# A change to a kernel

A Trainium2 kernel in Tile. Each change is traced through the code before it is run; then its result is given, and at the end why.

## The inputs

The reference program's inputs, by name, type and shape:

~~~text
x: float32 [1250, 768]
src: int32 [20000]
dst: int32 [20000]
edge_weight1: float32 [20000, 1]
L0_gnn_W_ah: float32 [768, 768]
L0_gnn_b_ah: float32 [768]
L0_gnn_W0: float32 [768, 768]
L0_gnn_a_src0: float32 [4, 192]
L0_gnn_a_dst0: float32 [4, 192]
L0_gnn_b0: float32 [768]
L0_gnn_W1: float32 [768, 768]
L0_gnn_a_src1: float32 [4, 192]
L0_gnn_a_dst1: float32 [4, 192]
L0_gnn_b1: float32 [768]
L0_gnn_W2: float32 [768, 768]
L0_gnn_a_src2: float32 [4, 192]
L0_gnn_a_dst2: float32 [4, 192]
L0_gnn_b2: float32 [768]
L0_gnn_W_out: float32 [2304, 768]
L0_gnn_b_out: float32 [768]
L0_mix_W_qkv: float32 [2304, 768]
L0_mix_W_proj: float32 [768, 768]
L0_mix_b_proj: float32 [768]
L0_ffn_Wd: float32 [64, 768]
L0_ffn_Wg: float32 [4, 64]
L0_ffn_We: float32 [4, 64, 64]
L0_ffn_be: float32 [4, 64]
L0_ffn_Wu: float32 [768, 64]
L0_ffn_gamma: float32 [768]
~~~

## The kernel

This version passes the check below. Parts that the changes do not touch are left out, as marked.

~~~python
from contextlib import ExitStack
import concourse.bass as bass
import concourse.tile as tile
from concourse import mybir
from concourse.masks import make_identity
from concourse._compat import with_exitstack
F32 = mybir.dt.float32
F32R = mybir.dt.float32r
F16 = mybir.dt.float16
BF = mybir.dt.bfloat16
I32 = mybir.dt.int32
AF = mybir.ActivationFunctionType
ALU = mybir.AluOpType
AX = mybir.AxisListType
PSUM = bass.MemoryType.PSUM
DRAM = bass.MemoryType.DRAM
N = 1250
D = 768
KC = 6
NT = 10
P = 128
H = 4
C = 192
CP1 = 193
E = 20000
EP = 125
EG = 160
EB = 4
NTAB = 3
TABF = 3060
NEG = -1e30
HSC = 16384.0
GATE = (0, 0)
EDGE0 = 20.0
EDGEB = 10.2
CHT = [(0, 384), (384, 384), (768, 482)]
CH3 = [(0, 418), (418, 416), (834, 416)]
def rows(t):
    return min(P, N - t * P)
def bcast(ap, parts):
    return bass.AP(tensor=ap.tensor, offset=ap.offset, ap=[[0, parts]] + [list(x) for x in ap.ap])
@with_exitstack
def gps_block(ctx, tc, x, src, dst, W_ah, b_ah, W0, as0, ad0, b0, W1, as1, ad1, b1, W2, as2, ad2, b2,
              W_out, b_out, WqkvT, WprojT, b_proj, WdT, WgT, WeT, be, WuT, gamma, out):
    nc = tc.nc
    V, S, G, T = nc.vector, nc.scalar, nc.gpsimd, nc.tensor
    Ws = [W0, W1, W2]
    a_s = [as0, as1, as2]
    a_d = [ad0, ad1, ad2]
    bs = [b0, b1, b2]
    cp = ctx.enter_context(tc.tile_pool(name="cp", bufs=1))
    dr = ctx.enter_context(tc.tile_pool(name="dr", bufs=1, space=DRAM))
    wp = ctx.enter_context(tc.tile_pool(name="wp", bufs=2))
    wr = ctx.enter_context(tc.tile_pool(name="wr", bufs=1))
    tabs = [dr.tile([4, P, TABF], F32, name=f"tab{i}") for i in range(NTAB)]
    keyD = dr.tile([2, EG, EP], F16, name="keyD")
    maskD = dr.tile([NT, P, N], BF, name="maskD")
    LD = dr.tile([N, N], F32, name="LD")
    x1D = dr.tile([D, N], F32, name="x1D")
    accD = dr.tile([N, D + 16], F32, name="accD")[:, 0:D]
    gacD = dr.tile([N, D], F32, name="gacD")
    rowD = dr.tile([24, N], F32, name="rowD")
    uvD = dr.tile([3, 8, N], F32, name="uvD")
    hD = [dr.tile([N, H, 2, CP1], F16, name=f"hD{l}") for l in range(3)]
    ident = cp.tile([P, P], F32, name="ident")
    make_identity(nc, ident)
    identb = cp.tile([P, P], BF, name="identb")
    V.tensor_copy(identb, ident)
    ones = cp.tile([P, P], F32, name="ones")
    V.memset(ones, 1.0)
    epsc = cp.tile([P, 1], F32, name="epsc")
    V.memset(epsc, 1e-5)
    bahc = cp.tile([P, KC], F32, name="bahc")
    bcol = cp.tile([P, 3, KC], F32, name="bcol")
    bout = cp.tile([P, D], F32, name="bout")
    wa = cp.tile([P, KC, 24], F32, name="wa")
    ssq = cp.tile([P, 12], F32, name="ssq")
    V.memset(ssq, 0.0)
    asd = cp.tile([P, NT, 24], F32, name="asd")
    V.memset(asd, 0.0)
    asd8 = cp.tile([P, NT, 24], F32, name="asd8")
    asd2 = cp.tile([P, NT, 24], F32, name="asd2")
    hsc = cp.tile([P, 3], F32, name="hsc")
    hisc = cp.tile([P, 3], F32, name="hisc")
    self_ = cp.tile([6, 3, P], F32, name="self")
    G.memset(self_, 1.0)
    G.affine_select(out=self_, in_=self_, compare_op=ALU.is_ge, fill=0.0, base=0,
                    pattern=[[128, 3], [1, P]], channel_multiplier=-64)
    G.affine_select(out=self_, in_=self_, compare_op=ALU.is_ge, fill=0.0, base=63,
                    pattern=[[-128, 3], [-1, P]], channel_multiplier=64)
    sel = cp.tile([6, 3, P], F32R, name="sel")
    V.tensor_copy(sel, self_)
    class Weights:
        def __init__(self, ap, c):
            self.c = c
            raw = wr.tile([P, 2304], F32, name="wraw", tag="wraw")
            self.raw = raw
            self.r3 = raw.rearrange("p (c o) -> p c o", c=c)
            nc.sync.dma_start(self.r3, ap)
        def split(self, parts=1, pool=False):
            hi = wp.tile([P, 2304], F32R, name="whi", tag="whi")
            lo = wp.tile([P, 2304], F32R, name="wlo", tag="wlo")
            w = 2304 // parts
            for i in range(parts):
                s_ = slice(i * w, (i + 1) * w)
                S.activation(hi[:, s_], self.raw[:, s_], AF.Copy)
                (G if pool else V).tensor_sub(lo[:, s_], self.raw[:, s_], hi[:, s_])
            self.hi = hi.rearrange("p (c o) -> p c o", c=self.c)
            self.lo = lo.rearrange("p (c o) -> p c o", c=self.c)
            return self
    def wview(W, o0, n):
        return W.rearrange("(c p) o -> p c o", p=P)[:, :, o0:o0 + n]
    def mm3(ps, pairs):
        k = len(pairs)
        for i, (ah, al, bh, bl) in enumerate(pairs):
            T.matmul(ps, ah, bh, start=(i == 0), stop=False)
            T.matmul(ps, ah, bl, start=False, stop=False)
            T.matmul(ps, al, bh, start=False, stop=(i == k - 1))
    class Side:
        def __init__(self):
            self.now = 0.0
            self.credit = 0.0
            self.q = []
        def add(self, gen, after=0.0):
            self.q.append((after, gen))
        def tick(self, pe, own=0.0):
            self.now += pe
            self.credit = min(self.credit + pe - own, 6.0)
            while self.credit > 0 and self.q:
                for i, (after, gen) in enumerate(self.q):
                    if after <= self.now:
                        break
                else:
                    break
                try:
                    r = next(gen)
                    if isinstance(r, tuple):
                        self.q[i] = (r[0], gen)
                    else:
                        self.credit -= r
                except StopIteration:
                    self.q.pop(i)
        def finish(self):
            for _, gen in self.q:
                for _ in gen:
                    pass
            self.q = []
    side = Side()
    es = ExitStack()
    ep = es.enter_context(tc.tile_pool(name="ep", bufs=1, side="right"))
    ep2 = es.enter_context(tc.tile_pool(name="ep2", bufs=3, side="right"))
    pp = ExitStack()
    psm = pp.enter_context(tc.tile_pool(name="psm", bufs=3, space=PSUM))
    pss = pp.enter_context(tc.tile_pool(name="pss", bufs=3, space=PSUM))
    pst = pp.enter_context(tc.tile_pool(name="pst", bufs=2, space=PSUM))
    pa = ExitStack()
    io = pa.enter_context(tc.tile_pool(name="io", bufs=2))
    ap1 = pa.enter_context(tc.tile_pool(name="ap1", bufs=1))
    xh = ap1.tile([P, KC, N], F32R, name="xh")
    xl = ap1.tile([P, KC, N], F32R, name="xl")
    kvbd = ap1.tile([P, KC, P], F32, name="kvbd")
    kse = ap1.tile([P, KC, 6], F32, name="kse")
    kvs = ExitStack()
    kv1 = kvs.enter_context(tc.tile_pool(name="kv1", bufs=1))
    ln1 = kvs.enter_context(tc.tile_pool(name="ln1", bufs=1))
    ln2 = kvs.enter_context(tc.tile_pool(name="ln2", bufs=2))
    lnx = kvs.enter_context(tc.tile_pool(name="lnx", bufs=10))
    def mmtile(name="mm"):
        return psm.tile([P, 512], F32, name=name, tag="mm")
    def sptile(name="sp"):
        return pss.tile([P, 512], F32, name=name, tag="sp")
    def trtile():
        return pst.tile([P, 4, P], F32, name="tr", tag="tr")
    def transp3(src_t, n, c0):
        ps = trtile()
        for c in range(3):
            T.transpose(ps[:, c, :n], src_t[:n, (c0 + c) * P:(c0 + c + 1) * P], ident[:n, :n])
        return ps[:, 0:3, :n]
    srci = ep.tile([EP, EG], I32, name="srci")
    dsti = ep.tile([EP, EG], I32, name="dsti")
    nc.scalar.dma_start(srci, src.rearrange("(p g) -> p g", p=EP))
    nc.scalar.dma_start(dsti, dst.rearrange("(p g) -> p g", p=EP))
    srcf = ep.tile([EP, EG], F32, name="srcf")
    dstf = ep.tile([EP, EG], F32, name="dstf")
    V.tensor_copy(srcf, srci)
    V.tensor_copy(dstf, dsti)
    for i, f in enumerate((srcf, dstf)):
        pk = trtile()
        T.transpose(pk[:, 0, :EP], f[:, 0:P], ident[:EP, :EP])
        T.transpose(pk[:EG - P, 1, :EP], f[:, P:EG], ident[:EP, :EP])
        kT = ep.tile([P, 2, EP], F16, name=f"kT{i}")
# ... lines 192 to 196 left out
    def load_x(t):
        n = rows(t)
        xts[t] = lnx.tile([P, D], F32, name="xt", tag="xt")
        nc.sync.dma_start(xts[t][:n], x[t * P:t * P + n, :])
    for t in range(2):
        load_x(t)
    wk0 = Weights(wview(WqkvT, D, 384), KC)
    for t in range(2, NT):
        load_x(t)
    zt = ep.tile([P, TABF // 4], F32, name="zt")
    G.memset(zt, 0.0)
    zt4 = bass.AP(tensor=zt.tensor, offset=zt.offset, ap=[list(zt.ap[0]), [0, 4], list(zt.ap[1])])
    def zero_table(i, t):
        G.tensor_copy(zt[0:1, 0:1], mvs[0:1, t, 0:1])
        G.memset(zt[0:1, 0:1], 0.0)
        for q in range(4):
            nc.sync.dma_start(tabs[i][q].rearrange("p (a f) -> p a f", a=4), zt4)
    mvs = ln1.tile([P, NT, 2], F32, name="mvs")
    V.memset(mvs, 1.0)
    rsd = ln1.tile([P, NT], F32, name="rsd")
    S.activation(rsd[:, 0:1], epsc, AF.Sqrt)
    def ln_stats(t0, t1):
        for t in range(t0, t1):
            n = rows(t)
            st = ln2.tile([P, 2, 6], F32, name="bnst", tag="bnst")
            V.bn_stats(st[:n, 0], xts[t][:n, 0:384])
            V.bn_stats(st[:n, 1], xts[t][:n, 384:768])
            V.bn_aggr(mvs[:n, t], st[:n])
        S.activation(rsd[:, t0:t1], mvs[:, t0:t1, 1], AF.Sqrt, bias=epsc)
        V.reciprocal(rsd[:, t0:t1], rsd[:, t0:t1])
    def ln_apply(t):
        n = rows(t)
        xn = ln2.tile([P, D], F32, name="xn", tag="xn")
        V.tensor_scalar(xn[:n], xts[t][:n], mvs[:n, t, 0:1], rsd[:n, t:t + 1], op0=ALU.subtract, op1=ALU.mult)
        for c0 in (0, 3):
            ps = transp3(xn, n, c0)
            S.activation(xh[:, c0:c0 + 3, t * P:t * P + n], ps, AF.Copy)
            V.tensor_sub(xl[:, c0:c0 + 3, t * P:t * P + n], ps, xh[:, c0:c0 + 3, t * P:t * P + n])
    ln_stats(0, 2)
    ln_apply(0)
    wk0.split(3)
    ln_apply(1)
    ln_stats(2, 5)
    zero_table(0, 4)
    key = ep.tile([EP, EG], F32, name="key")
    V.scalar_tensor_tensor(key, srcf, float(N), dstf, op0=ALU.mult, op1=ALU.add)
    kw = ep.tile([2, EP], F16, name="kw")
    V.memset(kw, 1.0)
    V.memset(kw[0:1], float(N))
    tri = ep.tile([P, P], F32, name="tri")
    G.memset(tri, 1.0)
    G.affine_select(out=tri, in_=tri, compare_op=ALU.is_ge, fill=257.0, base=0,
                    pattern=[[1, P]], channel_multiplier=-1)
    dmi = ep.tile([EP, 1], I32, name="dmi")
    G.iota(dmi, pattern=[[0, 1]], base=N * N, channel_multiplier=1)
    dmy = ep.tile([EP, 1], F32, name="dmy")
    V.tensor_copy(dmy, dmi)
    enc = ep.tile([EP, EG], F32, name="enc")
    idxf = ep.tile([EP, EG], F32, name="idxf")
    idx = ep.tile([EP, EG], I32, name="idx")
    bef = ep.tile([EP, EG], F32, name="bef")
    scr = ep.tile([EP, EP], BF, name="scr")
    tod = ep.tile([EP, EG], F32, name="tod")
    V.tensor_scalar(tod, key, -1.0, dmy, op0=ALU.mult, op1=ALU.add)
    tflat = [t.rearrange("q p (f o) -> (q p f) o", o=1) for t in tabs]
    def edges():
        kr = None
        for b in range(EG // EB):
            if b % 5 == 0:
                kr = ep2.tile([2, 5 * EB, EP], F16, name="kr")
                nc.sync.dma_start(kr, keyD[:, b * EB:(b + 5) * EB, :])
            pk = sptile("pk")
            kb = pk[:EP, :EB * EP].rearrange("p (g e) -> p g e", g=EB)
            T.matmul(kb, kw, kr[:, (b % 5) * EB:(b % 5 + 1) * EB, :], start=True, stop=True)
            for g in range(EB):
                gg = b * EB + g
                V.scalar_tensor_tensor(scr, kb[:, g], key[:, gg:gg + 1], tri[:EP, :EP], op0=ALU.is_equal,
                                       op1=ALU.mult, accum_out=enc[:, gg:gg + 1])
            if b % 2 == 0:
                continue
            sl = slice((b - 1) * EB, (b + 1) * EB)
            V.tensor_scalar(bef[:, sl], enc[:, sl], 256.0, None, op0=ALU.is_ge)
            V.tensor_mul(idxf[:, sl], tod[:, sl], bef[:, sl])
            V.tensor_add(idxf[:, sl], idxf[:, sl], key[:, sl])
            V.tensor_copy(idx[:, sl], idxf[:, sl])
            for gg in range((b - 1) * EB, (b + 1) * EB):
                G.indirect_dma_start(out=tflat[gg % NTAB],
                                     out_offset=bass.IndirectOffsetOnAxis(ap=idx[:, gg:gg + 1], axis=0),
                                     in_=enc[:, gg:gg + 1], in_offset=None, compute_op=ALU.add)
            yield 3.0
    ln_stats(5, NT)
    for i in (1, 2):
# ... lines 289 to 291 left out
    kt = kv1.tile([P, NT, 384], F32, name="kt")
    vtp = [kv1.tile([P, 3, 129], F32, name=f"vt{i}") for i in range(3)]
    for i in range(3):
        G.memset(vtp[i][:, :, 128:129], 1.0)
    side.now = 12.0
    def k_group(t, w):
        n = rows(t)
        sl = slice(t * P, t * P + n)
        pk = mmtile()
        mm3(pk[:n, :384], [(xh[:, c, sl], xl[:, c, sl], w.hi[:, c], w.lo[:, c]) for c in range(KC)])
        S.activation(kt[:n, t], pk[:n, :384], AF.Relu, scale=-1.0)
        S.activation(kt[:n, t], kt[:n, t], AF.Exp, scale=-1.0)
        side.tick(2.9, 0.5)
        V.scalar_tensor_tensor(kt[:n, t], pk[:n, :384], 1.0, kt[:n, t], op0=ALU.add, op1=ALU.max)
    def kv_group(t, vt, kv3):
        n = rows(t)
        for q in range(3):
            T.matmul(kv3[:, q], kt[:n, t, q * P:(q + 1) * P], vt[:n, q], start=(t == 0 and q == 0),
                     stop=(t == NT - 1 and q == 2), skip_group_check=True)
    def v_groups(w, nxt):
        kvp = sptile("kvp")
        kv3 = kvp[:, :387].rearrange("p (a e) -> p a e", a=3)
        vts = {}
        for t in range(NT):
            n = rows(t)
            sl = slice(t * P, t * P + n)
            pv = mmtile()
            mm3(pv[:n, :384], [(xh[:, c, sl], xl[:, c, sl], w.hi[:, c], w.lo[:, c]) for c in range(KC)])
            vts[t] = vtp[t % 3]
            S.activation(vts[t][:n, :, :128], pv[:n, :384].rearrange("p (a e) -> p a e", a=3), AF.Copy)
            if t:
                kv_group(t - 1, vts.pop(t - 1), kv3)
            if t == 3:
                nxt.split()
            side.tick(3.6, 0.1)
        return lambda: kv_group(NT - 1, vts.pop(NT - 1), kv3), kv3
    def kv_done(half, kv3):
        V.tensor_copy(kvbd[0:64, half * 3:half * 3 + 3, 0:64], kv3[0:64, :, 0:64])
        V.tensor_copy(kvbd[64:128, half * 3:half * 3 + 3, 64:128], kv3[64:128, :, 64:128])
        for q in range(3):
            V.tensor_copy(kse[0:64, half * 3 + q, 2 * q:2 * q + 1], kv3[0:64, q, 128:129])
            V.tensor_copy(kse[64:128, half * 3 + q, 2 * q + 1:2 * q + 2], kv3[64:128, q, 128:129])
    side.add(edges())
    for t in range(NT):
        if t == 0:
            wv0 = Weights(wview(WqkvT, 2 * D, 384), KC)
        k_group(t, wk0)
        if t + 2 < NT:
            ln_apply(t + 2)
        if t == 7:
            wv0.split()
    wk1 = Weights(wview(WqkvT, D + 384, 384), KC)
    last_kv, kv3 = v_groups(wv0, wk1)
    wv1 = Weights(wview(WqkvT, 2 * D + 384, 384), KC)
    for t in range(NT):
        k_group(t, wk1)
# ... lines 348 to 360 left out
    x1p = x1s.enter_context(tc.tile_pool(name="x1p", bufs=2))
    x1q = x1s.enter_context(tc.tile_pool(name="x1q", bufs=1))
    xfw = x1s.enter_context(tc.tile_pool(name="xfw", bufs=4))
    ms = ExitStack()
    mp2 = ms.enter_context(tc.tile_pool(name="mp2", bufs=2, side="right"))
    mp4 = ms.enter_context(tc.tile_pool(name="mp4", bufs=4, side="right"))
# ... lines 367 to 371 left out
    gid = cp.tile([P, P], F32, name="gid")
    def tables():
        cnts = {}
        for j in range(NT + 3):
            if j < NT:
                n = rows(j)
                cnt = mp4.tile([P, N], F32, name="cnt", tag="cnt")
# ... lines 379 to 390 left out
            ng = mp2.tile([P, N], BF, name="ng", tag="ng")
# ... lines 392 to 395 left out
            mst = mp2.tile([P, NT, P], BF, name="mst", tag="mst")
            for t0, t1 in ((0, 5), (5, 9), (9, 10)):
                pt = pst.tile([P, 8, P], BF, name="trb", tag="tr")
# ... lines 399 to 408 left out
    def attention_prep():
        yield from tables()
        ms.close()
        for l in range(3):
            yield from maxima(l)
    abs_ = {}
    raws = {}
    for l in range(3):
        for sd, a in enumerate((a_s[l], a_d[l])):
            abs_[l, sd] = x1q.tile([P, D], F32, name=f"ab{l}{sd}")
            nc.sync.dma_start(abs_[l, sd], bcast(a.rearrange("h c -> (h c)"), P))
    def fold_load(c):
        for l in range(3):
            raws[l, c] = xfw.tile([P, D], F32, name="xfw", tag="xfw")
            nc.sync.dma_start(raws[l, c], Ws[l][c * P:(c + 1) * P, :])
    def fold_vectors(c):
        for l in range(3):
            w = raws.pop((l, c))
            for sd in range(2):
                for h in range(H):
                    col = l * 8 + sd * 4 + h
                    asc = xfw.tile([P, C], BF, name="asc", tag="asc")
                    V.tensor_tensor_reduce(asc, w[:, h * C:(h + 1) * C], abs_[l, sd][:, h * C:(h + 1) * C],
                                           op0=ALU.mult, op1=ALU.add, scale=1.0, scalar=0.0,
                                           accum_out=wa[:, c, col:col + 1])
    fold_load(0)
    pr = [sptile(f"pr{i}") for i in range(3)]
    wh1 = Weights(wview(W_ah, 384, 384), KC)
    wq0 = None
    rows_todo = []
    for ct in range(KC):
        w = (wh0, wh1)[ct // 3]
        cc = ct % 3
        x1 = x1p.tile([P, N], F32, name="x1", tag="x1")
        if ct + 1 < KC:
            fold_load(ct + 1)
        fold_vectors(ct)
        for i, (n0, nn) in enumerate(CH3):
            ps = mmtile()
            mm3(ps[:, :nn], [(w.hi[:, c, cc * P:(cc + 1) * P], w.lo[:, c, cc * P:(cc + 1) * P],
                              xh[:, c, n0:n0 + nn], xl[:, c, n0:n0 + nn]) for c in range(KC)])
            S.activation(x1[:, n0:n0 + nn], ps[:, :nn], AF.Relu, bias=bahc[:, ct:ct + 1])
            if rows_todo:
                rows_todo.pop(0)()
            side.tick(3.8)
        def row_product(i, ct=ct, x1=x1):
            n0, nn = CH3[i]
            T.matmul(pr[i][:24, :nn], wa[:, ct], x1[:, n0:n0 + nn], start=(ct == 0), stop=(ct == KC - 1))
        rows_todo += [lambda i=i, f=row_product: f(i) for i in range(3)]
        nc.sync.dma_start(x1D[ct * P:(ct + 1) * P, :], x1)
        sq = x1q.tile([P, N], BF, name="sq", tag="sq")
        S.activation(sq, x1, AF.Square, accum_out=ssq[:, ct:ct + 1])
        if ct == 0:
            wh1.split()
            wq0 = Weights(wview(WqkvT, 0, 384), KC)
        if ct == 4:
            wq0.split()
    for f in rows_todo:
        f()
    rowt = x1q.tile([24, N], F32, name="rowt")
    for i, (n0, nn) in enumerate(CH3):
        V.tensor_copy(rowt[:, n0:n0 + nn], pr[i][:24, :nn])
    nc.sync.dma_start(rowD, rowt)
    def columns():
        for t in range(NT):
            n = rows(t)
            ps = trtile()
            T.transpose(ps[:n, 0, :24], rowt[:, t * P:t * P + n], ident[:24, :24])
            V.tensor_copy(asd[:n, t], ps[:n, 0, :24])
        V.tensor_scalar(asd8, asd, 0.8, None, op0=ALU.mult)
        V.tensor_scalar(asd2, asd, 0.2, None, op0=ALU.mult)
    columns()
    x1s.close()
    mps = {}
    def maxima(l):
        if 1 not in mps:
            side_ms = ExitStack()
            mps[0] = side_ms
            mps[1] = side_ms.enter_context(tc.tile_pool(name="mp1", bufs=1, side="right"))
            mps[2] = side_ms.enter_context(tc.tile_pool(name="mp2b", bufs=2, side="right"))
        mp1, mp2b = mps[1], mps[2]
        asb = mp1.tile([P, H, N], F32, name="asb", tag="asb")
        for h in range(H):
            nc.sync.dma_start(asb[:, h], bcast(rowD[l * 8 + h, :], P))
        mx = mp2b.tile([P, NT, H], F32, name="mx", tag="mx")
        V.memset(mx, 0.0)
        mks = {}
        for t in range(NT + 1):
            if t < NT:
                mks[t] = mp2b.tile([P, N], BF, name="mk", tag="mk")
# ... lines 499 to 504 left out
            for h in range(H):
                sc = mp1.tile([P, N], BF, name="msc", tag="msc")
# ... lines 507 to 511 left out
        V.scalar_tensor_tensor(mx, mx, 0.2, mx, op0=ALU.mult, op1=ALU.max)
        uv = mp2b.tile([P, NT, 8], F32, name="uv", tag="uv")
# ... lines 514 to 516 left out
        for t0 in (0, 4, 8):
# ... lines 518 to 522 left out
            uvr = mp2b.tile([8, 512], F32, name="uvr", tag="uvr")
# ... lines 524 to 527 left out
    q1 = qs.enter_context(tc.tile_pool(name="q1", bufs=1))
    q2 = qs.enter_context(tc.tile_pool(name="q2", bufs=2))
    q5 = qs.enter_context(tc.tile_pool(name="q5", bufs=5))
    bprow = q1.tile([P, D], F32, name="bprow")
    nc.sync.dma_start(bprow, bcast(b_proj, P))
    mq = {}
    def fold_kv(half):
        wpr = wr.tile([P, 2304], F32, name="wraw", tag="wraw")
        w3 = wpr.rearrange("p (c o) -> p c o", c=3)
        nc.sync.dma_start(w3, WprojT.rearrange("(c p) o -> p c o", p=P)[:, half * 3:half * 3 + 3, :])
        yield 0
        mh = wp.tile([P, 2304], F32R, name="whi", tag="whi").rearrange("p (c o) -> p c o", c=3)
        ml = wp.tile([P, 2304], F32R, name="wlo", tag="wlo").rearrange("p (c o) -> p c o", c=3)
        mq[half] = (mh, ml)
        kvTs = []
        for cc in range(3):
            ps = trtile()
            T.transpose(ps[:, 0], kvbd[:, half * 3 + cc], ident)
            kvTs.append(q2.tile([P, P], F32, name="kvT", tag="kvT"))
            V.tensor_copy(kvTs[-1], ps[:, 0])
            yield 0
            for o in range(2):
                osl = slice(o * 384, (o + 1) * 384)
                pm = mmtile()
                T.matmul(pm[:, :384], kvTs[cc], w3[:, cc, osl], start=True, stop=True)
                S.activation(mh[:, cc, osl], pm[:, :384], AF.Copy)
                V.tensor_sub(ml[:, cc, osl], pm[:, :384], mh[:, cc, osl])
                yield 0
    def q_groups(half, ci, wq):
        n0, nn = CHT[ci]
        qts = []
        for cc in range(3):
            ps = mmtile()
            mm3(ps[:, :nn], [(wq.hi[:, c, cc * P:(cc + 1) * P], wq.lo[:, c, cc * P:(cc + 1) * P],
                              xh[:, c, n0:n0 + nn], xl[:, c, n0:n0 + nn]) for c in range(KC)])
            qt = q5.tile([P, 482], F32, name="qt", tag="qt")
            qts.append(qt)
            S.activation(qt[:, :nn], ps[:, :nn], AF.Relu, scale=-1.0)
            S.activation(qt[:, :nn], qt[:, :nn], AF.Exp, scale=-1.0)
            yield nn / 128.0, 0.5
            V.scalar_tensor_tensor(qt[:, :nn], ps[:, :nn], 1.0, qt[:, :nn], op0=ALU.add, op1=ALU.max)
        pd = sptile("pd")
        for cc in range(3):
            T.matmul(pd[:6, :nn], kse[:, half * 3 + cc], qts[cc][:, :nn], start=(cc == 0), stop=(cc == 2))
        dn = q1.tile([6, 482], F32, name="dn", tag="dn")
        dh = q1.tile([6, 482], F32R, name="dh", tag="dh")
        dl = q1.tile([6, 482], F32R, name="dl", tag="dl")
        V.tensor_scalar(dn[:, :nn], pd[:6, :nn], 1e-6, None, op0=ALU.add)
        V.reciprocal(dn[:, :nn], dn[:, :nn])
        S.activation(dh[:, :nn], dn[:, :nn], AF.Copy)
        V.tensor_sub(dl[:, :nn], dn[:, :nn], dh[:, :nn])
        qh = q2.tile([P, 3, 482], F32R, name="qh", tag="qh")
        ql = q2.tile([P, 3, 482], F32R, name="ql", tag="ql")
        yield 2.0, 4.0
        for cc in range(3):
            pb = sptile("pb")
            T.matmul(pb[:, :nn], sel[:, cc], dh[:, :nn], start=True, stop=False)
            T.matmul(pb[:, :nn], sel[:, cc], dl[:, :nn], start=False, stop=True)
            V.tensor_mul(qts[cc][:, :nn], pb[:, :nn], qts[cc][:, :nn])
            S.activation(qh[:, cc, :nn], qts[cc][:, :nn], AF.Copy)
            V.tensor_sub(ql[:, cc, :nn], qts[cc][:, :nn], qh[:, cc, :nn])
        mq[half, ci] = (qh, ql)
        if (half, ci) == GATE:
            V.tensor_copy(gid[0:1, 0:1], ql[0:1, 2, 0:1])
            V.tensor_copy(gid, ident)
            side.add(attention_prep())
        yield 1.2, 3.0
    xadd = {}
    def mix_groups(half, ci):
        n0, nn = CHT[ci]
        qh, ql = mq.pop((half, ci))
        mh, ml = mq[half]
        for t in range(n0 // P, (n0 + nn + P - 1) // P):
            n = rows(t)
            sl = slice(t * P, t * P + n)
            qsl = slice(t * P - n0, t * P - n0 + n)
            st = io.tile([P, D], F32, name="st", tag="st")
            for o in range(2):
                osl = slice(o * 384, (o + 1) * 384)
                po = mmtile()
                mm3(po[:n, :384], [(qh[:, cc, qsl], ql[:, cc, qsl], mh[:, cc, osl], ml[:, cc, osl])
                                   for cc in range(3)])
                yield 1.45, 0.5 if half == 0 else 0.0
                if half == 0:
                    V.tensor_add(st[:n, osl], po[:n, :384], bprow[:n, osl])
                else:
                    S.activation(st[:n, osl], po[:n, :384], AF.Copy)
            if half == 0:
                nc.sync.dma_start(accD[sl, :], st[:n])
                G.dma_start(accD[sl, :], x[sl, :], accum_op=ALU.add)
            else:
                G.dma_start(accD[sl, :], st[:n], accum_op=ALU.add)
    def run(*gens):
        gens = list(gens)
        while gens:
            for g in list(gens):
                try:
                    pe, own = next(g)
                    side.tick(pe, own)
                except StopIteration:
                    gens.remove(g)
    def small(gen):
        for _ in gen:
            yield 0.6, 0.3
    fk0 = fold_kv(0)
    next(fk0)
    run(q_groups(0, 0, wq0))
    run(q_groups(0, 1, wq0), small(fk0))
    wq1 = Weights(wview(WqkvT, 384, 384), KC)
    run(mix_groups(0, 0))
    run(q_groups(0, 2, wq0))
    run(mix_groups(0, 1))
    wq1.split()
    run(q_groups(1, 0, wq1), mix_groups(0, 2))
    fk1 = fold_kv(1)
    next(fk1)
    run(q_groups(1, 1, wq1), small(fk1))
    wf = [Weights(wview(Ws[0], 0, 384), KC)]
    run(mix_groups(1, 0))
    run(q_groups(1, 2, wq1))
    run(mix_groups(1, 1))
    run(mix_groups(1, 2))
    qs.close()
    pa.close()
    fs = ExitStack()
    f1 = fs.enter_context(tc.tile_pool(name="f1", bufs=1))
    f2 = fs.enter_context(tc.tile_pool(name="f2", bufs=2))
    xch = f1.tile([P, KC, N], F32R, name="xch")
    xcl = f1.tile([P, KC, N], F32R, name="xcl")
    for c in range(KC):
        xc = f2.tile([P, N], F32, name="xc", tag="xc")
        nc.sync.dma_start(xc, x1D[c * P:(c + 1) * P, :])
        S.activation(xch[:, c], xc, AF.Copy)
        V.tensor_sub(xcl[:, c], xc, xch[:, c])
    def norm(w, l, half):
        sq = f1.tile([P, 2304], BF, name="wsq", tag="wsq")
        S.activation(sq, w.raw, AF.Square, accum_out=ssq[:, 6 + 2 * l + half:7 + 2 * l + half])
    def scale(l):
        pb = trtile()
        T.matmul(pb[:, 0, :12], ones, ssq, start=True, stop=True)
        nb = f2.tile([P, 4], F32, name="nb", tag="nb")
        V.reduce_sum(nb[:, 0:1], pb[:, 0, 0:6], axis=AX.X)
        V.reduce_sum(nb[:, 1:2], pb[:, 0, 6 + 2 * l:8 + 2 * l], axis=AX.X)
        V.tensor_scalar(nb[:, 0:2], nb[:, 0:2], 1e-30, None, op0=ALU.max)
        S.activation(nb[:, 0:2], nb[:, 0:2], AF.Sqrt)
        V.scalar_tensor_tensor(hisc[:, l:l + 1], nb[:, 0:1], 1.0 / HSC, nb[:, 1:2], op0=ALU.mult, op1=ALU.mult)
        V.reciprocal(hsc[:, l:l + 1], hisc[:, l:l + 1])
    def feat_groups(l, half, w):
        hds = hD[l].rearrange("n (g h) a c -> n g h a c", g=2)
        for t in range(NT):
            n = rows(t)
            sl = slice(t * P, t * P + n)
            ps = mmtile()
            mm3(ps[:n, :384], [(xch[:, c, sl], xcl[:, c, sl], w.hi[:, c], w.lo[:, c]) for c in range(KC)])
            yield 2.9, 0.7
            if half == 0 and t == 0:
                scale(l)
            ht = f2.tile([P, 2, 2, CP1], F16, name="ht", tag="ht")
            G.memset(ht[:, :, 0, C:CP1], 1.0)
            G.memset(ht[:, :, 1, C:CP1], 0.0)
            p3 = ps[:n, :384].rearrange("p (h c) -> p h c", h=2)
            S.activation(ht[:n, :, 0, :C], p3, AF.Copy, scale=hsc[:n, l:l + 1])
            V.scalar_tensor_tensor(ht[:n, :, 1, :C], p3, hsc[:n, l:l + 1],
                                   ht[:n, :, 0, :C], op0=ALU.mult, op1=ALU.subtract)
            nc.sync.dma_start(hds[sl, half], ht[:n])
    norm(wf[0], 0, 0)
    wf[0].split()
    wf.append(Weights(wview(Ws[0], 384, 384), KC))
    norm(wf[1], 0, 1)
    wf[1].split()
    for l in range(3):
        for half in range(2):
            i = 2 * l + half
            if i + 2 < 6:
                l2, h2 = divmod(i + 2, 2)
                wf.append(Weights(wview(Ws[l2], h2 * 384, 384), KC))
            run(feat_groups(l, half, wf[i]))
            if i + 2 < 6:
                norm(wf[i + 2], l2, h2)
                wf[i + 2].split()
    side.finish()
    fs.close()
    if 0 in mps:
        mps[0].close()
    pp.close()
    ho2 = ctx.enter_context(tc.tile_pool(name="ho2", bufs=2))
    bs_ = ExitStack()
    hp2 = bs_.enter_context(tc.tile_pool(name="hp2", bufs=2))
    hp4 = bs_.enter_context(tc.tile_pool(name="hp4", bufs=4))
    psm = bs_.enter_context(tc.tile_pool(name="psmB", bufs=2, space=PSUM))
    pst = bs_.enter_context(tc.tile_pool(name="pstB", bufs=1, space=PSUM))
    agp = bs_.enter_context(tc.tile_pool(name="agp", bufs=5, space=PSUM))
    NH = 12
    NG = NH * NT
    hss, ubs, vbs, wts, phs, pls, ags, outs = {}, {}, {}, {}, {}, {}, {}, {}
    def load_head(hd):
        l, h = divmod(hd, H)
        hs = hp2.tile([P, NT, 2, CP1], F16, name="hs", tag="hs")
        nc.sync.dma_start(hs[:, 0:9], hD[l][0:9 * P, h].rearrange("(t p) a c -> p t a c", p=P))
        nc.sync.dma_start(hs[:98, 9], hD[l][9 * P:N, h])
        hss[hd] = hs
        ubs[hd] = hp2.tile([P, N], F32, name="ub", tag="ub")
        vbs[hd] = hp2.tile([P, N], F32, name="vb", tag="vb")
        nc.sync.dma_start(ubs[hd], bcast(uvD[l, h, :], P))
        nc.sync.dma_start(vbs[hd], bcast(uvD[l, 4 + h, :], P))
    def col(hd):
        l, h = divmod(hd, H)
        return l * 8 + h
    def st_w(g):
        if g >= NG:
            return
        hd, j = divmod(g, NT)
        n = rows(j)
        c = col(hd)
        wts[g] = hp4.tile([P, N], F32, name="wt", tag="wt")
        V.scalar_tensor_tensor(wts[g][:n], ubs[hd][:n], asd8[:n, j, c:c + 1], vbs[hd][:n], op0=ALU.add, op1=ALU.max)
        G.dma_start(wts[g][:n], LD[j * P:j * P + n, :], accum_op=ALU.add)
    pfs = {}
    def st_p(g):
        if g >= NG:
            return
        hd, j = divmod(g, NT)
        n = rows(j)
        c = col(hd)
        wt = wts.pop(g)
        pf = hp2.tile([P, N], F32, name="pf", tag="pf")
        phs[g] = hp2.tile([P, N], F16, name="ph", tag="ph")
        S.activation(pf[:n], wt[:n], AF.Exp, bias=asd2[:n, j, c:c + 1])
        S.activation(phs[g][:n], wt[:n], AF.Exp, bias=asd2[:n, j, c:c + 1])
        pfs[g] = pf
    def st_l(g):
        if g >= NG:
            return
        hd, j = divmod(g, NT)
        n = rows(j)
        pls[g] = hp2.tile([P, N], F16, name="pl", tag="pl")
        V.tensor_sub(pls[g][:n], pfs.pop(g)[:n], phs[g][:n])
    def st_a(g):
        hd, j = divmod(g, NT)
        n = rows(j)
        if j == 0:
            ags[hd] = [agp.tile([P, 2, 256], F32, name="ag", tag="ag") for _ in range(5)]
        ph, pl, hs = phs.pop(g), pls.pop(g), hss[hd]
        for t in range(NT):
            m = rows(t)
            o = ags[hd][t // 2][:m, t % 2]
            dsl = slice(t * P, t * P + m)
            T.matmul(o[:, :CP1], ph[:n, dsl], hs[:n, j, 0], start=(j == 0 and t % 2 == 0), stop=False,
                     skip_group_check=True)
            T.matmul(o[:, :C], ph[:n, dsl], hs[:n, j, 1, :C], start=False, stop=False, skip_group_check=True)
            T.matmul(o[:, :CP1], pl[:n, dsl], hs[:n, j, 0], start=False, stop=(j == NT - 1),
                     skip_group_check=True)
    def evac(hd):
# ... lines 781 to 783 left out
        if h % 2 == 0:
            outs[hd // 2] = ho2.tile([P, NT, 2 * C], F32, name="outp", tag="outp")
        outp = outs[hd // 2]
        rs = hp2.tile([P, NT], F32, name="rs", tag="rs")
# ... lines 788 to 796 left out
        for t in range(NT):
# ... lines 798 to 801 left out
            else:
                V.tensor_scalar(o, ag[t // 2][:m, t % 2, :C], rs[:m, t:t + 1], None, op0=ALU.mult)
    def wo_view(pi):
        return W_out.rearrange("(c p) o -> p c o", p=P)[:, pi * 3:pi * 3 + 3, :]
    wos = {}
    nts = {}
    def node_tile(pi, t, pst_, pool):
        n = rows(t)
        l, q = divmod(pi, 2)
        ps = pst_.tile([P, 4, P], F32, name="tr", tag="tr")
        for c in range(3):
            T.transpose(ps[:, c, :n], outs[pi][:n, t, c * P:(c + 1) * P], ident[:n, :n])
        nf = pool.tile([P, 3, P], F32, name="nf", tag="nf")
        nh = pool.tile([P, 3, P], F32R, name="nh", tag="nh")
        nl = pool.tile([P, 3, P], F32R, name="nl", tag="nl")
# ... lines 817 to 821 left out
    def out_product(pi, t, o, psm_):
        n = rows(t)
        nh, nl = nts[pi, t]
        w = wos[pi]
        osl = slice(o * 384, (o + 1) * 384)
        po = psm_.tile([P, 512], F32, name="mm", tag="mm")
        mm3(po[:n, :384], [(nh[:, c, :n], nl[:, c, :n], w.hi[:, c, osl], w.lo[:, c, osl]) for c in range(3)])
        return po
    def project(pi):
        sts = {}
        node_tile(pi, 0, pst, ho2)
        yield
        for t in range(NT):
            n = rows(t)
            sl = slice(t * P, t * P + n)
            st = hp2.tile([P, D], F32, name="st", tag="st")
            for o in range(2):
                osl = slice(o * 384, (o + 1) * 384)
                po = out_product(pi, t, o, psm)
                if o == 0 and t + 1 < NT:
                    node_tile(pi, t + 1, pst, ho2)
                yield
                if pi == 0:
                    V.tensor_add(st[:n, osl], po[:n, :384], bout[:n, osl])
                else:
                    S.activation(st[:n, osl], po[:n, :384], AF.Copy)
            nts.pop((pi, t))
            if pi == 0:
                nc.sync.dma_start(gacD[sl, :], st[:n])
            else:
                G.dma_start(gacD[sl, :], st[:n], accum_op=ALU.add)
        outs.pop(pi)
    fill = iter(())
    load_head(0)
    for g in range(3):
        st_w(g)
    st_p(0)
    st_l(0)
    for g in range(NG):
        hd, j = divmod(g, NT)
        pi = hd // 2
        if j == 0 and hd:
            evac(hd - 1)
        if j == 2 and hd + 1 < NH:
            load_head(hd + 1)
        if hd % 2 == 0 and j == 0 and pi:
            fill = project(pi - 1)
        st_w(g + 3)
        st_p(g + 1)
        if j == 0 and hd:
            next(fill, None)
        if j == 0 and hd and hd % 2 == 0:
            next(fill, None)
        st_a(g)
        next(fill, None)
        st_l(g + 1)
        if hd % 2 == 0 and j == 4:
            wos[pi] = Weights(wo_view(pi), 3)
        if hd % 2 == 1 and j == 6:
            wos[pi].split()
    for _ in fill:
        pass
    evac(NH - 1)
    bs_.close()
    tp1 = ctx.enter_context(tc.tile_pool(name="tp1", bufs=1))
    tp2 = ctx.enter_context(tc.tile_pool(name="tp2", bufs=2))
    gb = tp1.tile([64, D], F32, name="gb")
    nc.sync.dma_start(gb, bcast(gamma, 64))
    wu = tp1.tile([64, D], F32, name="wu")
    nc.sync.dma_start(wu, WuT)
    V.tensor_mul(wu, wu, gb)
    wd = tp1.tile([P, KC, 64], F32, name="wd")
    nc.sync.dma_start(wd, WdT.rearrange("(c p) r -> p c r", p=P))
    wx = tp1.tile([65, 324], F32, name="wx")
# ... lines 896 to 900 left out
    prio = tp1.tile([P, 4], F32, name="prio")
    for e in range(4):
        V.memset(prio[:, e:e + 1], float(4 - e))
    tokm = tp1.tile([P, 1], F32, name="tokm")
    V.memset(tokm, 1.0)
    V.memset(tokm[0:5], 0.0)
    tp5 = ctx.enter_context(tc.tile_pool(name="tp5", bufs=6))
    psm = ctx.enter_context(tc.tile_pool(name="psmT", bufs=4, space=PSUM))
    pst = ctx.enter_context(tc.tile_pool(name="pstT", bufs=4, space=PSUM))
    gts, xrs, ys, pos, mvt, yns, yTs, tTs, fls = {}, {}, {}, {}, {}, {}, {}, {}, {}
    def trT():
        return pst.tile([P, 4, P], F32, name="tr", tag="tr")
    def mmT():
        return psm.tile([P, 512], F32, name="mm", tag="mm")
    def t_load(t):
        if t >= NT:
            return
        n = rows(t)
        gts[t] = tp2.tile([P, D], F32, name="gt", tag="gt")
        nc.sync.dma_start(gts[t][:n], gacD[t * P:t * P + n, :])
        xrs[t] = tp2.tile([P, D], F32, name="xr", tag="xr")
        nc.sync.dma_start(xrs[t][:n], accD[t * P:t * P + n, :])
    def t_sum(t):
        n = rows(t)
        y = tp5.tile([P, D], F32, name="y", tag="y")
# ... lines 926 to 931 left out
        st = tp2.tile([P, 2, 6], F32, name="bnst", tag="bnst")
        V.bn_stats(st[:n, 0], y[:n, 0:384])
        V.bn_stats(st[:n, 1], y[:n, 384:768])
        mvt[t] = tp2.tile([P, 2], F32, name="bnmv", tag="bnmv")
        V.bn_aggr(mvt[t][:n], st[:n])
    def t_norm(t):
        n = rows(t)
        mv = mvt.pop(t)
        rs = tp2.tile([P, 1], F32, name="bnrs", tag="bnrs")
        S.activation(rs[:n], mv[:n, 1:2], AF.Sqrt, bias=epsc[:n])
        V.reciprocal(rs[:n], rs[:n])
        yns[t] = tp2.tile([P, D], F32, name="yn", tag="yn")
        V.tensor_scalar(yns[t][:n], ys[t][:n], mv[:n, 0:1], rs[:n], op0=ALU.subtract, op1=ALU.mult)
    def t_transpose(t):
        n = rows(t)
        yn = yns.pop(t)
        yT = tp2.tile([P, KC, P], F32, name="yT", tag="yT")
        for c0 in (0, 3):
            ps = trT()
            for c in range(3):
                T.transpose(ps[:, c, :n], yn[:n, (c0 + c) * P:(c0 + c + 1) * P], ident[:n, :n])
            S.activation(yT[:, c0:c0 + 3, :n], ps[:, 0:3, :n], AF.Copy)
        yTs[t] = yT
    def t_down(t):
        n = rows(t)
        yT = yTs.pop(t)
        pg = mmT()
        for c in range(KC):
            T.matmul(pg[:64, :n], wd[:, c], yT[:, c, :n], start=(c == 0), stop=(c == KC - 1))
        tT = tp2.tile([65, P], F32, name="tT", tag="tT")
        G.memset(tT[64:65], 1.0)
        S.activation(tT[:64, :n], pg[:64, :n], AF.Gelu)
        tTs[t] = tT
    def t_experts(t):
# ... lines 966 to 969 left out
        mxl = tp2.tile([P, 1], F32, name="mxl", tag="mxl")
        V.reduce_max(mxl[:n], lg, axis=AX.X)
        nm = tp2.tile([P, 1], F32, name="nm", tag="nm")
        V.tensor_scalar(nm[:n], mxl[:n], -1.0, None, op0=ALU.mult)
        ex = tp2.tile([P, 4], F32, name="ex", tag="ex")
        se = tp2.tile([P, 1], F32, name="se", tag="se")
        S.activation(ex[:n], lg, AF.Exp, bias=nm[:n], accum_out=se[:n])
        oh = tp2.tile([P, 4], F32, name="oh", tag="oh")
        V.scalar_tensor_tensor(oh[:n], lg, mxl[:n], prio[:n], op0=ALU.is_equal, op1=ALU.mult)
        mp_ = tp2.tile([P, 1], F32, name="mpr", tag="mpr")
        V.reduce_max(mp_[:n], oh[:n], axis=AX.X)
        fl = tp2.tile([P, 64], F32, name="fl", tag="fl")
# ... lines 982 to 990 left out
    def t_full(t):
        n = rows(t)
        p2 = trT()
        T.transpose(p2[:64, 0, :n], fls.pop(t)[:n], ident[:n, :n])
        fT = tp2.tile([64, P], F32, name="fT", tag="fT")
        V.tensor_copy(fT[:, :n], p2[:64, 0, :n])
        fls[t] = fT
    def t_up(t):
        n = rows(t)
        fT = fls.pop(t)
        y = ys.pop(t)
        ot = tp2.tile([P, D], F32, name="ot", tag="ot")
        for o in range(2):
            osl = slice(o * 384, (o + 1) * 384)
            po = mmT()
            T.matmul(po[:n, :384], fT[:, :n], wu[:, osl], start=True, stop=True)
            V.tensor_add(ot[:n, osl], po[:n, :384], y[:n, osl])
        nc.sync.dma_start(out[t * P:t * P + n, :], ot[:n])
# ... lines 1009 to 1032 left out
_INS = ['x', 'src', 'dst', 'L0_gnn_W_ah', 'L0_gnn_b_ah', 'L0_gnn_W0', 'L0_gnn_a_src0', 'L0_gnn_a_dst0', 'L0_gnn_b0',
# ... lines 1034 to 1036 left out
_OUTS = [((1250, 768), 'float32')]
def _layout(inputs):
    import numpy as np
    i = {k: np.asarray(v) for k, v in inputs.items()}
    i['WqkvT'] = i['L0_mix_W_qkv'].T
    i['WprojT'] = i['L0_mix_W_proj'].T
    i['WdT'] = i['L0_ffn_Wd'].T
    i['WgT'] = i['L0_ffn_Wg'].T
    i['WeT'] = i['L0_ffn_We'].transpose(2, 0, 1).reshape(64, 256)
    i['be'] = i['L0_ffn_be'].reshape(256)
    i['WuT'] = i['L0_ffn_Wu'].T
    return {k: np.ascontiguousarray(i[k]) for k in _INS}
def kernel(**inputs):
# ... lines 1050 to 1057 left out
    for name in _INS:
        a = laid[name]
        arrays[f"in_{name}_dram"] = a
        args.append(nc.dram_tensor(f"in_{name}_dram", a.shape, _mybir.dt.from_np(a.dtype), kind="ExternalInput").ap())
    for i, (shape, dtype) in enumerate(_OUTS):
        dt = _mybir.dt.from_np(_np.dtype(dtype))
        args.append(nc.dram_tensor(f"out_{i}_dram", shape, dt, kind="ExternalOutput").ap())
# ... lines 1065 to 1069 left out
~~~

## The check

Each version is built for the chip and then run in the instruction-level simulator with its race detector on. The run must end, and the outputs must be finite and agree with the reference within bounds. A version can fail by a data race, a semaphore race, a deadlock, NaN or inf, wrong values, a read of memory that it has not written, or a refusal by the build. The simulator fills memory that was never written with NaN and refuses most reads of bytes that still belong to an earlier tile. Tile gives a tile its slot at its first write; tiles of one tag take their slots in the order in which the code first writes them, while other ready work may be reordered; a deadlock over slots is found when the kernel is built. The race detector takes semaphore waits and drains, with what follows from them, as order. Queue order serves between TensorE's matmuls and transposes, except in the row-tile case below; on another engine it does not order a compute instruction's write after an earlier compute instruction's read, whatever the distance. It also counts as data races, when nothing orders them, two engines on one PSUM bank and 32-partition quadrant, reads included; two matmuls from different row tiles of one tiling mode into one bank and quadrant; and two Pool instructions in which different Q7 cores both read or both write the same 16 partitions, the cores being counted from each operand's start partition. A wait on an engine's compute instruction covers its earlier compute instructions. Most reads of SBUF or PSUM bytes last written under another tensor's name are refused, padding included.

## Change 1, to the kernel above

~~~diff
--- before.py
+++ after.py
@@ -30,11 +30,10 @@
 TABF = 3060
 NEG = -1e30
 HSC = 16384.0
-GATE = (0, 0)
+GATE = (0, 2)
 EDGE0 = 20.0
 EDGEB = 10.2
 CHT = [(0, 384), (384, 384), (768, 482)]
-CH3 = [(0, 418), (418, 416), (834, 416)]
 def rows(t):
     return min(P, N - t * P)
 def bcast(ap, parts):
@@ -156,8 +155,15 @@
     pa = ExitStack()
     io = pa.enter_context(tc.tile_pool(name="io", bufs=2))
     ap1 = pa.enter_context(tc.tile_pool(name="ap1", bufs=1))
-    xh = ap1.tile([P, KC, N], F32R, name="xh")
-    xl = ap1.tile([P, KC, N], F32R, name="xl")
+    xhs, xls = [], []
+    def new_x():
+        xhs[:] = [ap1.tile([P, KC, w], F32R, name=f"xh{r}", tag=f"xh{r}") for r, (_, w) in enumerate(CHT)]
+        xls[:] = [ap1.tile([P, KC, w], F32R, name=f"xl{r}", tag=f"xl{r}") for r, (_, w) in enumerate(CHT)]
+    def x_tile(t):
+        r = min(t // 3, 2)
+        sl = slice(t * P - CHT[r][0], t * P - CHT[r][0] + rows(t))
+        return xhs[r][:, :, sl], xls[r][:, :, sl]
+    new_x()
     kvbd = ap1.tile([P, KC, P], F32, name="kvbd")
     kse = ap1.tile([P, KC, 6], F32, name="kse")
     kvs = ExitStack()
@@ -228,10 +234,11 @@
         n = rows(t)
         xn = ln2.tile([P, D], F32, name="xn", tag="xn")
         V.tensor_scalar(xn[:n], xts[t][:n], mvs[:n, t, 0:1], rsd[:n, t:t + 1], op0=ALU.subtract, op1=ALU.mult)
+        xh, xl = x_tile(t)
         for c0 in (0, 3):
             ps = transp3(xn, n, c0)
-            S.activation(xh[:, c0:c0 + 3, t * P:t * P + n], ps, AF.Copy)
-            V.tensor_sub(xl[:, c0:c0 + 3, t * P:t * P + n], ps, xh[:, c0:c0 + 3, t * P:t * P + n])
+            S.activation(xh[:, c0:c0 + 3], ps, AF.Copy)
+            V.tensor_sub(xl[:, c0:c0 + 3], ps, xh[:, c0:c0 + 3])
     ln_stats(0, 2)
     ln_apply(0)
     wk0.split(3)
@@ -296,9 +303,9 @@
     side.now = 12.0
     def k_group(t, w):
         n = rows(t)
-        sl = slice(t * P, t * P + n)
+        xh, xl = x_tile(t)
         pk = mmtile()
-        mm3(pk[:n, :384], [(xh[:, c, sl], xl[:, c, sl], w.hi[:, c], w.lo[:, c]) for c in range(KC)])
+        mm3(pk[:n, :384], [(xh[:, c], xl[:, c], w.hi[:, c], w.lo[:, c]) for c in range(KC)])
         S.activation(kt[:n, t], pk[:n, :384], AF.Relu, scale=-1.0)
         S.activation(kt[:n, t], kt[:n, t], AF.Exp, scale=-1.0)
         side.tick(2.9, 0.5)
@@ -314,9 +321,9 @@
         vts = {}
         for t in range(NT):
             n = rows(t)
-            sl = slice(t * P, t * P + n)
+            xh, xl = x_tile(t)
             pv = mmtile()
-            mm3(pv[:n, :384], [(xh[:, c, sl], xl[:, c, sl], w.hi[:, c], w.lo[:, c]) for c in range(KC)])
+            mm3(pv[:n, :384], [(xh[:, c], xl[:, c], w.hi[:, c], w.lo[:, c]) for c in range(KC)])
             vts[t] = vtp[t % 3]
             S.activation(vts[t][:n, :, :128], pv[:n, :384].rearrange("p (a e) -> p a e", a=3), AF.Copy)
             if t:
@@ -443,16 +450,16 @@
         if ct + 1 < KC:
             fold_load(ct + 1)
         fold_vectors(ct)
-        for i, (n0, nn) in enumerate(CH3):
+        for i, (n0, nn) in enumerate(CHT):
             ps = mmtile()
             mm3(ps[:, :nn], [(w.hi[:, c, cc * P:(cc + 1) * P], w.lo[:, c, cc * P:(cc + 1) * P],
-                              xh[:, c, n0:n0 + nn], xl[:, c, n0:n0 + nn]) for c in range(KC)])
+                              xhs[i][:, c], xls[i][:, c]) for c in range(KC)])
             S.activation(x1[:, n0:n0 + nn], ps[:, :nn], AF.Relu, bias=bahc[:, ct:ct + 1])
             if rows_todo:
                 rows_todo.pop(0)()
             side.tick(3.8)
         def row_product(i, ct=ct, x1=x1):
-            n0, nn = CH3[i]
+            n0, nn = CHT[i]
             T.matmul(pr[i][:24, :nn], wa[:, ct], x1[:, n0:n0 + nn], start=(ct == 0), stop=(ct == KC - 1))
         rows_todo += [lambda i=i, f=row_product: f(i) for i in range(3)]
         nc.sync.dma_start(x1D[ct * P:(ct + 1) * P, :], x1)
@@ -466,7 +473,7 @@
     for f in rows_todo:
         f()
     rowt = x1q.tile([24, N], F32, name="rowt")
-    for i, (n0, nn) in enumerate(CH3):
+    for i, (n0, nn) in enumerate(CHT):
         V.tensor_copy(rowt[:, n0:n0 + nn], pr[i][:24, :nn])
     nc.sync.dma_start(rowD, rowt)
     def columns():
@@ -559,7 +566,7 @@
         for cc in range(3):
             ps = mmtile()
             mm3(ps[:, :nn], [(wq.hi[:, c, cc * P:(cc + 1) * P], wq.lo[:, c, cc * P:(cc + 1) * P],
-                              xh[:, c, n0:n0 + nn], xl[:, c, n0:n0 + nn]) for c in range(KC)])
+                              xhs[ci][:, c], xls[ci][:, c]) for c in range(KC)])
             qt = q5.tile([P, 482], F32, name="qt", tag="qt")
             qts.append(qt)
             S.activation(qt[:, :nn], ps[:, :nn], AF.Relu, scale=-1.0)
@@ -617,6 +624,13 @@
                 G.dma_start(accD[sl, :], x[sl, :], accum_op=ALU.add)
             else:
                 G.dma_start(accD[sl, :], st[:n], accum_op=ALU.add)
+    def load_x1(r):
+        n0, w = CHT[r]
+        for c in range(KC):
+            xc = q2.tile([P, 482], F32, name="xc", tag="xc")
+            nc.sync.dma_start(xc[:, :w], x1D[c * P:(c + 1) * P, n0:n0 + w])
+            S.activation(xhs[r][:, c], xc[:, :w], AF.Copy)
+            V.tensor_sub(xls[r][:, c], xc[:, :w], xhs[r][:, c])
     def run(*gens):
         gens = list(gens)
         while gens:
@@ -639,74 +653,67 @@
     run(mix_groups(0, 1))
     wq1.split()
     run(q_groups(1, 0, wq1), mix_groups(0, 2))
+    new_x()
+    load_x1(0)
     fk1 = fold_kv(1)
     next(fk1)
     run(q_groups(1, 1, wq1), small(fk1))
+    load_x1(1)
     wf = [Weights(wview(Ws[0], 0, 384), KC)]
     run(mix_groups(1, 0))
     run(q_groups(1, 2, wq1))
+    load_x1(2)
     run(mix_groups(1, 1))
     run(mix_groups(1, 2))
     qs.close()
-    pa.close()
     fs = ExitStack()
     f1 = fs.enter_context(tc.tile_pool(name="f1", bufs=1))
     f2 = fs.enter_context(tc.tile_pool(name="f2", bufs=2))
-    xch = f1.tile([P, KC, N], F32R, name="xch")
-    xcl = f1.tile([P, KC, N], F32R, name="xcl")
-    for c in range(KC):
-        xc = f2.tile([P, N], F32, name="xc", tag="xc")
-        nc.sync.dma_start(xc, x1D[c * P:(c + 1) * P, :])
-        S.activation(xch[:, c], xc, AF.Copy)
-        V.tensor_sub(xcl[:, c], xc, xch[:, c])
     def norm(w, l, half):
         sq = f1.tile([P, 2304], BF, name="wsq", tag="wsq")
         S.activation(sq, w.raw, AF.Square, accum_out=ssq[:, 6 + 2 * l + half:7 + 2 * l + half])
     def scale(l):
         pb = trtile()
         T.matmul(pb[:, 0, :12], ones, ssq, start=True, stop=True)
-        nb = f2.tile([P, 4], F32, name="nb", tag="nb")
+        nb = cp.tile([P, 4], F32, name="nb", tag="nb")
         V.reduce_sum(nb[:, 0:1], pb[:, 0, 0:6], axis=AX.X)
         V.reduce_sum(nb[:, 1:2], pb[:, 0, 6 + 2 * l:8 + 2 * l], axis=AX.X)
         V.tensor_scalar(nb[:, 0:2], nb[:, 0:2], 1e-30, None, op0=ALU.max)
         S.activation(nb[:, 0:2], nb[:, 0:2], AF.Sqrt)
         V.scalar_tensor_tensor(hisc[:, l:l + 1], nb[:, 0:1], 1.0 / HSC, nb[:, 1:2], op0=ALU.mult, op1=ALU.mult)
         V.reciprocal(hsc[:, l:l + 1], hisc[:, l:l + 1])
+    def feature(l, half, t, w, xt_, pool):
+        n = rows(t)
+        ps = mmtile()
+        mm3(ps[:n, :384], [(xt_[0][:, c], xt_[1][:, c], w.hi[:, c], w.lo[:, c]) for c in range(KC)])
+        yield 2.9, 0.7
+        if half == 0 and t == 0:
+            scale(l)
+        ht = pool.tile([P, 2, 2, CP1], F16, name="ht", tag="ht")
+        G.memset(ht[:, :, 0, C:CP1], 1.0)
+        G.memset(ht[:, :, 1, C:CP1], 0.0)
+        p3 = ps[:n, :384].rearrange("p (h c) -> p h c", h=2)
+        S.activation(ht[:n, :, 0, :C], p3, AF.Copy, scale=hsc[:n, l:l + 1])
+        V.scalar_tensor_tensor(ht[:n, :, 1, :C], p3, hsc[:n, l:l + 1],
+                               ht[:n, :, 0, :C], op0=ALU.mult, op1=ALU.subtract)
+        nc.sync.dma_start(hD[l].rearrange("n (g h) a c -> n g h a c", g=2)[t * P:t * P + n, half], ht[:n])
     def feat_groups(l, half, w):
-        hds = hD[l].rearrange("n (g h) a c -> n g h a c", g=2)
         for t in range(NT):
-            n = rows(t)
-            sl = slice(t * P, t * P + n)
-            ps = mmtile()
-            mm3(ps[:n, :384], [(xch[:, c, sl], xcl[:, c, sl], w.hi[:, c], w.lo[:, c]) for c in range(KC)])
-            yield 2.9, 0.7
-            if half == 0 and t == 0:
-                scale(l)
-            ht = f2.tile([P, 2, 2, CP1], F16, name="ht", tag="ht")
-            G.memset(ht[:, :, 0, C:CP1], 1.0)
-            G.memset(ht[:, :, 1, C:CP1], 0.0)
-            p3 = ps[:n, :384].rearrange("p (h c) -> p h c", h=2)
-            S.activation(ht[:n, :, 0, :C], p3, AF.Copy, scale=hsc[:n, l:l + 1])
-            V.scalar_tensor_tensor(ht[:n, :, 1, :C], p3, hsc[:n, l:l + 1],
-                                   ht[:n, :, 0, :C], op0=ALU.mult, op1=ALU.subtract)
-            nc.sync.dma_start(hds[sl, half], ht[:n])
+            yield from feature(l, half, t, w, x_tile(t), f2)
     norm(wf[0], 0, 0)
     wf[0].split()
     wf.append(Weights(wview(Ws[0], 384, 384), KC))
     norm(wf[1], 0, 1)
     wf[1].split()
-    for l in range(3):
-        for half in range(2):
-            i = 2 * l + half
-            if i + 2 < 6:
-                l2, h2 = divmod(i + 2, 2)
-                wf.append(Weights(wview(Ws[l2], h2 * 384, 384), KC))
-            run(feat_groups(l, half, wf[i]))
-            if i + 2 < 6:
-                norm(wf[i + 2], l2, h2)
-                wf[i + 2].split()
+    for i in range(4):
+        l2, h2 = divmod(i + 2, 2)
+        wf.append(Weights(wview(Ws[l2], h2 * 384, 384), KC))
+        run(feat_groups(i // 2, i % 2, wf[i]))
+        norm(wf[i + 2], l2, h2)
+        wf[i + 2].split()
     side.finish()
     fs.close()
+    pa.close()
     if 0 in mps:
         mps[0].close()
     pp.close()
@@ -851,7 +858,18 @@
             else:
                 G.dma_start(gacD[sl, :], st[:n], accum_op=ALU.add)
         outs.pop(pi)
-    fill = iter(())
+    def features2():
+        for t in range(NT):
+            n = rows(t)
+            xq = ho2.tile([P, KC, P], F32, name="xq", tag="xq")
+            nc.sync.dma_start(xq[:, :, :n], x1D.rearrange("(c p) n -> p c n", p=P)[:, :, t * P:t * P + n])
+            xqh = ho2.tile([P, KC, P], F32R, name="xqh", tag="xqh")
+            xql = ho2.tile([P, KC, P], F32R, name="xql", tag="xql")
+            S.activation(xqh[:, :, :n], xq[:, :, :n], AF.Copy)
+            V.tensor_sub(xql[:, :, :n], xq[:, :, :n], xqh[:, :, :n])
+            for half in range(2):
+                yield from feature(2, half, t, wf[4 + half], (xqh[:, :, :n], xql[:, :, :n]), hp2)
+    fill = features2()
     load_head(0)
     for g in range(3):
         st_w(g)
@@ -875,6 +893,9 @@
         st_a(g)
         next(fill, None)
         st_l(g + 1)
+        if pi == 0 and hd == 1 and j == 9:
+            for _ in fill:
+                pass
         if hd % 2 == 0 and j == 4:
             wos[pi] = Weights(wo_view(pi), 3)
         if hd % 2 == 1 and j == 6:
~~~

### Trace

1. The hunks, in order.
   - Constants: `GATE` goes from (0, 0) to (0, 2). `CH3` is removed.
   - `xh`/`xl` become lists `xhs`/`xls` of three tiles each in `ap1` (bufs=1), tags `xh0..2` and `xl0..2`, widths 384, 384, 482. `new_x()` fills the lists in place and `x_tile(t)` slices them.
   - `ln_apply`, `k_group`, `v_groups`: operands come from `x_tile(t)`.
   - The x1 loop, `row_product` and `rowt`: chunks from `CHT`.
   - `q_groups`: moving operand is `xhs[ci][:, c]`, `xls[ci][:, c]`.
   - `load_x1(r)`: `x1D` into `xc` (`q2`, new tag), then into `xhs[r]`, `xls[r]`.
   - Driver: `new_x()` and `load_x1(0..2)` between the second-half `q_groups`. `pa.close()` moves after `fs.close()`. `xch`/`xcl` go.
   - `scale`: `nb` moves to `cp`. `feature` is split out. The layer loop runs four times.
   - Phase B: `features2` is the first `fill`, with `xq`, `xqh`, `xql` in `ho2` and `ht` in `hp2`. It is drained at hd=1, j=9.

2. Index arithmetic of `x_tile`. t=0: r=0, slice 0..128. t=4: r=1, 512-384=128..256. t=9: r=min(3,2)=2, 1152-768=384, plus 98 gives 482, the tile width. `ln_apply` writes all ten before their readers: the loop calls `ln_apply(t + 2)` after `k_group(t)`, so t=9 is written at trip 7 and read at trip 9. This part holds.

3. Chunks of `CHT` in the x1 loop. Widths 384, 384, 482 sum to 1250, and each is at most 512 fp32 columns of one bank. `x1` columns 0..1250 are all covered, and `pr[i][:24, :nn]` uses the same `nn` when written and copied. Closed by `for i, (n0, nn) in enumerate(CHT)` in all three places.

4. `GATE = (0, 2)`. Does the condition still fire once? `run(q_groups(0, 2, wq0))` reaches `if (half, ci) == GATE`, where `ql` has just been written for nn=482. `side.add(attention_prep())` then runs later than before, but before `side.finish()`, which drains the queue. Phase B reads `uvD` and `LD` only after that.

5. The driver around `new_x()`. First the lookup time matters. `q_groups` holds `xhs[ci][:, c], xls[ci][:, c]` inside its generator body, so the list is indexed when `run` advances the generator. `new_x` assigns `xhs[:] = [... for r, (_, w) in enumerate(CHT)]`, so all three entries are replaced at once, in place.

6. Run the calls by hand.
   - `run(q_groups(1, 0, wq1), mix_groups(0, 2))`: reads the old `xhs[0]`, holding normalised x. Correct.
   - `new_x()`: `xhs[0]`, `xhs[1]`, `xhs[2]` and the `xls` entries are now six fresh tiles, none written.
   - `load_x1(0)`: six trips of c write `xhs[0][:, c]` and `xls[0][:, c]` from `x1D[..., 0:384]`. Only r=0 is written.
   - `run(q_groups(1, 1, wq1), small(fk1))`: ci=1, so the first `mm3` takes `xhs[1][:, 0]`, `xls[1][:, 0]` as moving operands.
   - `load_x1(1)` comes only after that.

   Question: does any line write the new `xhs[1]` before that matmul?

7. The writers of `xhs` elements are `ln_apply` and `load_x1`. All `ln_apply` calls lie in the k loop, long before, and wrote the old tile objects. `load_x1(0)` touches only index 0. So the matmuls of `q_groups(1, 1)` name a tile with no earlier write in the code: 3 values of cc times 6 of c times 3 matmuls, 54 in all. The same happens for ci=2: `run(q_groups(1, 2, wq1))` precedes `load_x1(2)`.

8. Could the old bytes make it harmless? With bufs=1 the new `xh1` would share the slot of the old `xh1`, which still contains the right x. But those bytes were last written under the earlier tile, and the check refuses most reads of bytes last written under another tensor's name. A tile receives its slot at its first write, and here that write, in `load_x1(1)`, also lies behind the reads as a write after a read. Either way the read has no producer in its own tile. No schedule can repair this, since no edge can put the later write in front of the earlier read.

9. Could it end as a build stop instead? A read of a slotless tile might be rejected at build, or the scheduler might not place it. The printed code does not settle how the builder treats it. The fault itself is a read before any write.

10. The late binding in `feature`. `mmtile` and `trtile` refer to `psm` and `pst`, which the function rebinds to `psmB` and `pstB` before `features2` first advances, so phase B uses live pools with 2+1+5 = 8 banks. `scale(2)` runs there at t=0, half=0 and reads `ssq`, all written by `norm` earlier.

11. Slots of `whi`/`wlo` (2 each) in phase B. `wf[4]` and `wf[5]` fill both. `wos[0].split()` comes at hd=1, j=6 (g=16). By then `next(fill)` has run 17 times plus once extra at g=10, so 18 of 20 matmul groups are traced; group 19 (t=9, half 0), traced at g=17, still reads `wf[4]`. Does the split deadlock? Its write waits for group 19. That group needs `xqh` of t=9 from ScalarE, later in code than the split's activation but not of its tag, so it may be placed ahead. No cycle of same-tag first writes appears: `mm`, `xq`, `xqh` do not depend on `wos[0]` before `project(0)` at g=20. A residual possibility, not a finding.

12. Contents and order in phase B. `hD[2]` is first loaded by `load_head(8)` at g=72, and `features2` is drained at g=19. `wf[4]` and `wf[5]` exist, since `range(4)` appends indices 2 to 5. PSUM operands are read by ScalarE and VectorE only, and the GpSimd memsets on `ht` are in SBUF. These places hold.

13. Weighing. The certain fault is step 6: `new_x()` swaps in unwritten tiles for r=1 and r=2 while `q_groups(1, 1)` and `q_groups(1, 2)` still expect normalised x. It is met before anything in phase B, and on every schedule. The forecast is a refused read of a tile that was never written, or whose bytes belong to the earlier tile. A stop at build over the same read is the second possibility.

Verdict before the run: it reads memory that it has not written, or goes out of bounds (chance of passing: 3 in 100).

### Result

The version read memory that it had not written, or went out of bounds.

~~~text
RuntimeError: Attempt to read data for sbuf tensor xh1_3933 (id: 371) accessed memory that's potentially conflicting with
  - xh1_131 (line 160, id: 23)
~~~

## Trying a fix

Steps 6 to 8 found this. `xh1_3933` is the tile that the driver's `new_x()` put into `xhs[1]`, and `xh1_131` (line 160) is the earlier holder of its slot; the reader is `q_groups(1, 1, wq1)`. A repair can replace each region at its own `load_x1(r)`, which mends `xh2` too.

~~~diff
--- before.py
+++ after.py
@@ -627,4 +627,6 @@
     def load_x1(r):
         n0, w = CHT[r]
+        xhs[r] = ap1.tile([P, KC, w], F32R, name=f"xh{r}", tag=f"xh{r}")
+        xls[r] = ap1.tile([P, KC, w], F32R, name=f"xl{r}", tag=f"xl{r}")
         for c in range(KC):
             xc = q2.tile([P, 482], F32, name="xc", tag="xc")
@@ -654,5 +656,4 @@
     wq1.split()
     run(q_groups(1, 0, wq1), mix_groups(0, 2))
-    new_x()
     load_x1(0)
     fk1 = fold_kv(1)
~~~

Each `load_x1(r)` now follows `q_groups(1, r)`, the last reader of the old region, so that reader keeps normalised x and the new tile is written before `feat_groups` reads it. Tags, widths and pools stay, so the space total is unchanged. The slot waits change, but they point backwards in the code. The main risk is a fault in phase B that the refused read hid, such as the `whi` turnover at g=16; none was found by recounting. Chance of passing: 86 in 100.

The patched version passed the check.

The run confirms that per-region replacement in `load_x1(r)` removes the refused read, and that phase B, `whi` turnover included, passes; the patched version was not run on a chip. The patch cures the fault and gives up no part of the change: `x1` still enters regions 0 and 1 between the second-half `q_groups`. `new_x()` now serves only the first allocation. No run tested the `xhs` and `xls` lines separately.

## Why change 1 failed

The deciding rule comes from the check: most reads of bytes that still belong to an earlier tile are refused. Before the change, `xh` and `xl` were allocated once and kept the normalised x, while x1 went into separate tiles, `xch` and `xcl`, after the last `q_groups`.

Chip: not settled, not run. `ap1` has bufs=1 and tag `xh1` one shape, so the bytes likely still held the right x.

The trace in hindsight. Steps 5 to 8 decided it, and step 8 also foresaw the holder. Four details are false, though the conclusions drawn in the trace stand. Step 1 puts `load_x1(0..2)` between the second-half `q_groups`, but `load_x1(2)` comes after the last of them, `run(q_groups(1, 2, wq1))`. Step 7 puts all `ln_apply` calls in the k loop, but `ln_apply(0)` and `ln_apply(1)` are called before it. Step 10 says that `norm` wrote all of `ssq`, but columns 0 to 5 come from `S.activation(sq, x1, AF.Square, accum_out=ssq[:, ct:ct + 1])` in the x1 loop, and `norm` writes only 6 to 11. Step 3 places its `for` line in three places, but `row_product` has `n0, nn = CHT[i]`.

Step 9's doubt is settled: the build accepted the read and the run refused it. Step 11's residual deadlock doubt over `whi` and `wlo` is settled for the build and simulator, since the patched version keeps those lines and passes; its count of 17 + 1 = 18 groups at g=16 holds.

To carry over. When a set of tiles held in a list is reallocated in one call but refilled piece by piece, check for each index that the last reader of the old contents that goes through the list looks up its tile before the reallocation, and that the refill comes before the first reader of the new tile.
